# A change to a kernel

A Trainium2 kernel in raw Bass. Each change is traced through the code before it is run; then its result is given, and at the end why.

## The inputs

From the reference program:

~~~python
kernel_name = 'mk_xattn_ffn_d1_seqx_r8_e52e14'
~~~

The reference program's inputs, by name, type and shape:

~~~text
x: float32 [32, 56, 128]
ctx_1024: float32 [32, 1500, 128]
L0_xattn_Wq: float32 [128, 128]
L0_xattn_Wk: float32 [128, 128]
L0_xattn_Wv: float32 [128, 128]
L0_xattn_gru_wih: float32 [384, 128]
L0_xattn_gru_whh: float32 [384, 128]
L0_xattn_gru_bih: float32 [384]
L0_xattn_gru_bhh: float32 [384]
L0_xattn_slot_norm_w: float32 [128]
L0_xattn_input_norm_w: float32 [128]
L0_ffn_router_w: float32 [8, 128]
L0_ffn_w1: float32 [8, 512, 128]
L0_ffn_w2: float32 [8, 128, 512]
~~~

## The kernel

This version passes the check below. Parts that the changes do not touch are left out, as marked.

~~~python
from contextlib import ExitStack
import numpy as np
import concourse.bass as bass
from concourse import mybir
from concourse.alu_op_type import AluOpType as ALU
ACT = mybir.ActivationFunctionType
F32, F16 = mybir.dt.float32, mybir.dt.float16
AX_X = mybir.AxisListType.X
BATCH, SLOTS, D = 32, 56, 128
TOKENS = 1500
TP = 125
TPE = TP + 1
CHUNKS = TOKENS // TP
HALF = CHUNKS // 2
HI, LO = 0, 1
ITERS = 3
PAIR = 8
NPAIR = BATCH // PAIR
GROUP = 2
NG = PAIR // GROUP
GW = GROUP * SLOTS
PW = PAIR * SLOTS
ROWS = 2 * SLOTS
RT = PW // ROWS
STEPS = ITERS * PAIR
GSTEPS = ITERS * NG
RAW = 3
BANK = 512
TILE_TURNS = 2 * BANK // D
CTILES = 2 * CHUNKS // TILE_TURNS
EXPERTS, HIDDEN = 8, 512
HC = HIDDEN // D
CH = EXPERTS * HC
DOWN_LAG = CTILES
HRING = 4
PADW = PW + D - ROWS
WTILES = EXPERTS
SCALE = float(D) ** -0.5
CTX_UP, QK_UP, ATTN_UP, W_UP = 64.0, 64.0, 2.0 ** 15, 64.0
EPS_RMS, EPS_ATTN, EPS_LN = 1e-6, 1e-6, 1e-5
DMA = 16
XDMA_ROWS = 112
def slot_attention_moe(nc, x, ctx, wq, wk, wv, wih, whh, bih, bhh, slot_w, input_w, router, w1, w2, out):
    with ExitStack() as stack:
        def sb(name, shape, dt=F32):
            return stack.enter_context(nc.sbuf_tensor(name, shape, dt))
        def psum(name, shape):
            return stack.enter_context(nc.psum_tensor(name, shape, F32))
        def sem(name):
            return stack.enter_context(nc.semaphore(name))
# ... lines 51 to 74 left out
        x_in = sb("x_in", [ROWS, RT, D])
        acc = sb("acc", [ROWS, RT, D])
        normed = sb("normed", [ROWS, RT, D])
        stats = sb("stats", [ROWS, RT, 6])
        mv = sb("mv", [ROWS, RT, 2])
        row_var = sb("row_var", [ROWS, RT])
        row_rstd = sb("row_rstd", [ROWS, RT])
        ycols = sb("ycols", [128, PW])
        ycols16 = sb("ycols16", [128, 2, PW], F16)
        hidden = sb("hidden", [128, HRING, 2, PADW], F16)
        w1_t = sb("w1_t", [128, 2, EXPERTS, HIDDEN], F16)
        w2_t = sb("w2_t", [128, 2, EXPERTS, HIDDEN], F16)
        router_raw = sb("router_raw", [EXPERTS, D])
        router_t = sb("router_t", [128, EXPERTS])
        early = soft[:, :, :, :].rearrange("p r c k -> p (r c k)")
        stage = early[:, 0:2 * HC * D].rearrange("p (s c d) -> p s c d", s=2, c=HC)
        gru_raw = early[:, 2 * HC * D:2 * HC * D + 6 * D].rearrange("p (g d) -> p g d", d=D)
        wih_t = early[:, 2 * HC * D + 6 * D:2 * HC * D + 9 * D]
        wq_sb = sb("wq_sb", [128, D])
        wk_sb = sb("wk_sb", [128, D])
        wv_sb = sb("wv_sb", [128, D])
        wx_t = sb("wx_t", [128, 3 * D])
        wh_t = sb("wh_t", [128, 3 * D])
        wqk = sb("wqk", [128, D])
        vec_raw = sb("vec_raw", [8, D])
        vec = sb("vec", [128, 8])
        key_scale = sb("key_scale", [128, 1])
        value_scale = sb("value_scale", [128, 1])
        half_rz = sb("half_rz", [128, 2])
        ident = sb("ident", [128, 128])
        ones = sb("ones", [128, 128])
        ident16 = sb("ident16", [128, 128], F16)
# ... lines 107 to 115 left out
        rs_z = sb("rs_z", [ROWS, RT, EXPERTS])
        rs_e = sb("rs_e", [ROWS, RT, EXPERTS])
        rs_p = sb("rs_p", [ROWS, RT, EXPERTS])
        rs_k = sb("rs_k", [ROWS, RT, EXPERTS])
        rs_1 = sb("rs_1", [ROWS, RT, EXPERTS])
        rs_q = sb("rs_q", [ROWS, RT, EXPERTS])
        rs_m = sb("rs_m", [ROWS, RT])
        mix = sb("mix", [ROWS, RT, EXPERTS])
        score_ps = psum("score_ps", [128, 4, 512])
        upd_ps = psum("upd_ps", [128, 2, 512])
        gru_ps = psum("gru_ps", [128, 2, 512])
        Q_COLS, QT_COLS, SSQ_COL = slice(0, D), slice(D, D + GW), slice(D + GW, D + GW + 1)
        consts_ready = sem("consts_ready")
        wq_loaded, wk_loaded, wv_loaded = sem("wq_loaded"), sem("wk_loaded"), sem("wv_loaded")
        vec_loaded, gruw_loaded, router_loaded = sem("vec_loaded"), sem("gruw_loaded"), sem("router_loaded")
        stage_loaded = [sem("stage_loaded0"), sem("stage_loaded1")]
        ctx_loaded = [sem(f"ctx_loaded{r}") for r in range(RAW)]
        x_loaded, out_stored = sem("x_loaded"), sem("out_stored")
        setup_mm, setup_copied = sem("setup_mm"), sem("setup_copied")
        wtile_turned, wtile_copied = sem("wtile_turned"), sem("wtile_copied")
        squared, ssq_ready, ctx_scaled = sem("squared"), sem("ssq_ready"), sem("ctx_scaled")
        rows_hi_ready, rows_ready, ctx_turned = sem("rows_hi_ready"), sem("rows_ready"), sem("ctx_turned")
        cols_turned = [sem(f"cols_turned{b}") for b in range(PAIR)]
        cols_by_dve, cols_by_act = sem("cols_by_dve"), sem("cols_by_act")
        scores_ready, max_ready, shift_ready = sem("scores_ready"), sem("max_ready"), sem("shift_ready")
        exp_ready, den_ready, rden_ready = sem("exp_ready"), sem("den_ready"), sem("rden_ready")
        den_scaled, inv_ready, r_ghn_ready = sem("den_scaled"), sem("inv_ready"), sem("r_ghn_ready")
        soft_ready, attn_hi_ready, attn_ready = sem("soft_ready"), sem("attn_hi_ready"), sem("attn_ready")
        upd_ready, upd_normed = sem("upd_ready"), sem("upd_normed")
        gates_mm, gates_tanh, npre_ready = sem("gates_mm"), sem("gates_tanh"), sem("npre_ready")
        cand_ready, h_ready = sem("cand_ready"), sem("h_ready")
# ... lines 147 to 154 left out
        h_turned, x1_ready, var_ready, rstd_ready = sem("h_turned"), sem("x1_ready"), sem("var_ready"), sem("rstd_ready")
        zeros_ready, pads_filled = sem("zeros_ready"), sem("pads_filled")
        y_hi_ready, y_split = sem("y_hi_ready"), sem("y_split")
        wtile_hi = sem("wtile_hi")
# ... lines 159 to 163 left out
        LN_PER = 3
        LNT_PER = 2 * RT
        assert NG == RT and GW == ROWS
        def ln_tile(t):
            return RT + t + 1
        def tile_done_at(n):
            t, rest = divmod(n - LAG - GROUP - 1, GROUP)
            t -= GSTEPS - NG
            return t if 0 <= t < RT and rest == 0 else None
        def nth(i, per, n):
            return i * per + n
        def wait(eng, semaphore, value):
            eng.wait_ge(semaphore, value)
        def wait_reuse(eng, semaphore, i, per, n):
            if n >= 1:
                eng.wait_ge(semaphore, nth(i, per, n))
        class Chain:
            def __init__(self, eng, semaphore):
                self.eng, self.semaphore, self.base, self.count = eng, semaphore, 0, 0
            def enter(self, base):
                self.base, self.count = base, 0
            def link(self, ins):
                self.count += 1
                ins.then_inc(self.semaphore, 1)
                self.eng.wait_ge(self.semaphore, self.base + self.count)
        PRODUCTS = ((HI, HI), (HI, LO), (LO, HI))
        LAST = GSTEPS - 1
        FIRST_TILES = (RT - 1) * ROWS
        def gate_bank(gs):
            return score_ps[:, 0] if gs == LAST else gru_ps[:, 0]
        LAG = 3
        PREP = PAIR + 2
        EARLY = 2
        QUERIES_AT, TURN_Q_AT = 5 * HC + 1, 6 * HC + 3
        def early_at(n):
            b, rest = divmod(n - STEPS, GROUP)
            return b if 0 <= b < EARLY and rest == 0 else None
        ROUNDS = STEPS + LAG + 1
        def gates_at(n):
            gs, rest = divmod(n - LAG - 1, GROUP)
            return gs if 0 <= gs < GSTEPS and rest == 0 else None
        def slots_at(n):
            return gates_at(n - 1)
        def queries_at(n):
            m, rest = divmod(n + 2, GROUP)
            return m if rest == 0 and NG <= m < GSTEPS else None
        def up_home(n):
            return (score_ps if n % 4 < 2 else upd_ps)[:, n % 2, 0:PW]
        def cand_home(gs):
            return upd_ps[:, gs % 2, 2 * GW:3 * GW]
        def z_cand_home(gs):
            return upd_ps[:, gs % 2, 3 * GW:4 * GW]
        def squares(b):
            return ctx_cols[0:TP, b].rearrange("p h c d -> p (h c d)").bitcast(F32)\
                .rearrange("p (c d) -> p c d", c=CHUNKS)
        def cols_tile(b, t):
            flat = ctx_cols[:, b].rearrange("p h c d -> p (h c d)").bitcast(F32)
            return flat[:, t * BANK:(t + 1) * BANK]
        def raw_uses(b):
            return len(range(b % RAW, PAIR, RAW))
        def batch_of(i, b):
            return i * PAIR + b
        block = stack.enter_context(nc.Block())
        @block.sync
        def _(sp):
            def load_ctx(j, b):
                r = b % RAW
                src = ctx[batch_of(j, b):batch_of(j, b) + 1].rearrange("o (p c) d -> p (o c) d", c=CHUNKS)
                if b >= RAW:
                    wait(sp, rows_ready, nth(j, PAIR, b - RAW + 1))
                elif j > 0:
                    wait(sp, rows_ready, nth(j, PAIR, b + RAW * (raw_uses(b) - 1) + 1 - PAIR))
                sp.dma_start(ctx_raw[0:XDMA_ROWS, r], src[0:XDMA_ROWS]).then_inc(ctx_loaded[r], DMA)
                sp.dma_start(ctx_raw[XDMA_ROWS:TP, r], src[XDMA_ROWS:TP]).then_inc(ctx_loaded[r], DMA)
            def turn_ctx(j, b):
                wait(sp, rows_ready, nth(j, PAIR, b + 1))
                sp.dma_start(ctx_cols[:, b].rearrange("p h c d -> p (h c) d"),
                             ctx_rows[:, b].rearrange("p h c d -> p (h c d)"), transpose=True)\
                    .then_inc(cols_turned[b], DMA)
            def rows_of(t, j):
                return t[j * PAIR:(j + 1) * PAIR].rearrange("(t b) k d -> (b k) t d", b=2)
            load_ctx(0, 0)
            sp.dma_start(x_in[:], rows_of(x, 0)).then_inc(x_loaded, DMA)
            sp.dma_start(wq_sb[:], wq).then_inc(wq_loaded, DMA)
            sp.dma_start(wk_sb[:], wk).then_inc(wk_loaded, DMA)
            sp.dma_start(vec_raw[0:3, :], bih.rearrange("(g d) -> g d", d=D)).then_inc(vec_loaded, DMA)
            sp.dma_start(vec_raw[3:6, :], bhh.rearrange("(g d) -> g d", d=D)).then_inc(vec_loaded, DMA)
            sp.dma_start(vec_raw[6:7, :], slot_w.rearrange("(g d) -> g d", d=D)).then_inc(vec_loaded, DMA)
            sp.dma_start(vec_raw[7:8, :], input_w.rearrange("(g d) -> g d", d=D)).then_inc(vec_loaded, DMA)
            sp.dma_start(wv_sb[:], wv).then_inc(wv_loaded, DMA)
            sp.dma_start(gru_raw[:, 0:3, :], wih.rearrange("(g p) d -> p g d", p=128)).then_inc(gruw_loaded, DMA)
            sp.dma_start(gru_raw[:, 3:6, :], whh.rearrange("(g p) d -> p g d", p=128)).then_inc(gruw_loaded, DMA)
            sp.dma_start(router_raw[:], router).then_inc(router_loaded, DMA)
            load_ctx(0, 1)
            load_ctx(0, 2)
            zeros = hidden[0:128 - TP, :, :, :].rearrange("p r h w -> p (r h w)")[:, 0:2 * CHUNKS * D]
            sp.wait_ge(zeros_ready, 1)
            sp.dma_start(ctx_rows[TP:128].rearrange("p b h c d -> p b (h c d)"),
                         zeros.unsqueeze(1).to_broadcast([128 - TP, PAIR, 2 * CHUNKS * D])).then_inc(pads_filled, DMA)
            def load_weights(t):
                if t >= 2:
                    sp.wait_ge(wtile_turned, t - 1)
                if t < WTILES:
                    src = w1[t].rearrange("(c p) d -> p c d", p=128)
                else:
                    src = w2[t - WTILES].rearrange("d (c p) -> d c p", p=128)
                sp.dma_start(stage[:, t % 2], src).then_inc(stage_loaded[t % 2], DMA)
            load_weights(0)
            load_weights(1)
            for k in range(1, PAIR):
                if k + RAW - 1 < PAIR:
                    load_ctx(0, k + RAW - 1)
                load_weights(2 * k)
                load_weights(2 * k + 1)
            def body(i, more):
                if more:
                    for b in range(RAW):
                        load_ctx(i + 1, b)
                    wait(sp, x1_ready, nth(i, RT, RT))
                    sp.dma_start(x_in[:], rows_of(x, i + 1)).then_inc(x_loaded, DMA)
                    for b in range(PAIR):
                        if b + RAW < PAIR:
                            load_ctx(i + 1, b + RAW)
                        turn_ctx(i + 1, b)
                wait(sp, mixed, nth(i, EXPERTS, EXPERTS))
                sp.dma_start(rows_of(out, i), acc[:]).then_inc(out_stored, DMA)
            sp.wait_ge(pads_filled, DMA)
            for i in range(NPAIR):
                body(i, i < NPAIR - 1)
            sp.wait_ge(out_stored, DMA * (NPAIR + 1))
        @block.tensor
        def _(pe):
            def turn_ctx(j, b, t):
                n = CTILES * b + t
                if t == 0:
                    wait(pe, rows_ready, nth(j, PAIR, b + 1))
                if t == 2:
                    wait_reuse(pe, cols_by_dve, j, PAIR, b + 1)
                else:
                    wait_reuse(pe, cols_by_act, j, 2 * PAIR, 2 * (b - 1) + t + 1)
                bank = upd_ps[:, n % 2, :].bitcast(F16)
                for k in range(TILE_TURNS):
                    part, c = divmod(TILE_TURNS * t + k, CHUNKS)
                    mm = pe.transpose(bank[:, k * D:(k + 1) * D], ctx_rows[:, b, part, c, :], ident16[:, :])
                mm.then_inc(ctx_turned, 1)
            def turn_normed(n):
                wait(pe, normed_ready, n)
                for t in range(RT):
                    mm = pe.transpose(gru_ps[:, 1, t * ROWS:(t + 1) * ROWS], normed[:, t, :],
                                      ident[0:ROWS, 0:ROWS])
                mm.then_inc(normed_turned, RT)
            def turn_slots(i, t):
                wait(pe, h_ready, nth(i, GSTEPS, GSTEPS - NG + t + 1))
                wait_reuse(pe, x1_ready, i, RT, t)
                pe.transpose(gru_ps[0:ROWS, 1, t * D:(t + 1) * D], h[:, t, :], ident[:, :]).then_inc(h_turned, 1)
            def turn_ffn_input(i, t):
                if t == 0:
                    wait(pe, shift_ready, nth(i, STEPS, STEPS))
                wait(pe, normed_ready, nth(i, LNT_PER, ln_tile(t)))
                home = score_ps[:, 2, 0:ROWS] if t == RT - 1 else score_ps[:, 3, t * ROWS:(t + 1) * ROWS]
                pe.transpose(home, normed[:, t, :], ident[0:ROWS, 0:ROWS]).then_inc(normed_turned, 1)
            def queries(i, m):
                g = m % NG
                wait(pe, h_squared, nth(i, GSTEPS, m + 1))
                wait_reuse(pe, qk_ready, i, GSTEPS, m)
                pe.matmul(gru_ps[0:GW, 1, SSQ_COL], h_sq[:, :], ones[:, 0:1], start=True, stop=True)
                pe.matmul(gru_ps[0:GW, 1, Q_COLS], h[:, g, :], wqk[:, :], start=True, stop=True).then_inc(q_mm, 1)
            def first_queries(i):
                wait(pe, h_squared, nth(i, GSTEPS, NG))
                for m in range(NG):
                    pe.matmul(gru_ps[0:GW, 0, m:m + 1], ycols[:, m * GW:(m + 1) * GW], ones[:, 0:1], start=True, stop=True)
                for m in range(NG):
                    mm = pe.matmul(gru_ps[0:GW, 1, m * D:(m + 1) * D], h[:, m, :], wqk[:, :], start=True, stop=True)
                mm.then_inc(q_mm, NG)
            def turn_first_q(i):
                wait(pe, q_ready, nth(i, GSTEPS, NG))
                for m in range(NG):
                    mm = pe.transpose(gru_ps[:, 0, m * GW:(m + 1) * GW], normed[:, m, :], ident[0:GW, 0:GW])
                mm.then_inc(q_turned, NG)
            def turn_q(i, m):
                wait(pe, q_ready, nth(i, GSTEPS, m + 1))
                pe.transpose(gru_ps[:, 1, QT_COLS], q_rows[:, :], ident[0:GW, 0:GW]).then_inc(q_turned, 1)
            def scores(i, s):
                b, g = s % PAIR, (s // GROUP) % NG
# ... lines 348 to 359 left out
                for c in range(CHUNKS):
                    o = (c % HALF) * SLOTS
                    for n, (cp, qp) in enumerate(PRODUCTS):
                        mm = pe.matmul(score_ps[:, 2 * (s % 2) + c // HALF, o:o + SLOTS], ctx_cols[:, b, cp, c, :],
                                       qk[:, g, qp, (b % GROUP) * SLOTS:(b % GROUP + 1) * SLOTS],
                                       start=(n == 0), stop=(n == 2))
                mm.then_inc(scores_ready, 1)
            def update_hi(i, s):
                b, gs = s % PAIR, s // GROUP
# ... lines 369 to 380 left out
            def update_lo(i, s):
                b, gs = s % PAIR, s // GROUP
                wait(pe, attn_ready, nth(i, STEPS, s + 1))
                o = (b % GROUP) * SLOTS
                for c in range(CHUNKS):
                    pe.matmul(upd_ps[:, gs % 2, o:o + SLOTS], ctx_rows[0:TPE, b, HI, c, :],
                              attn[0:TPE, s % 3, LO, c, :], start=False, stop=(c == CHUNKS - 1), skip_group_check=True)
                for c in range(CHUNKS):
                    mm = pe.matmul(upd_ps[:, gs % 2, GW + o:GW + o + SLOTS], ones16[0:TPE, :],
                                   attn[0:TPE, s % 3, LO, c, :], start=False, stop=(c == CHUNKS - 1),
                                   skip_group_check=True)
                mm.then_inc(upd_ready, 1)
            GATE_COLS = [slice(k * GW, (k + 1) * GW) for k in range(4)]
            def gates_of_slots(i, gs):
                if gs == LAST:
                    wait(pe, shift_ready, nth(i, STEPS, STEPS - 1))
                else:
                    wait_reuse(pe, npre_ready, i, GSTEPS, gs)
                for part in range(3):
                    cols = GATE_COLS[part if part < 2 else 3]
                    mm = pe.matmul(gate_bank(gs)[:, cols], wh_t[:, part * D:(part + 1) * D], h[:, gs % NG, :],
                                   start=(part == 0), stop=(part == 2), skip_group_check=True)
                mm.then_inc(last_ghn_mm if gs == LAST else ghn_mm, 1)
            def gates_of_updates(i, gs):
                wait(pe, upd_normed, nth(i, GSTEPS, gs + 1))
                if gs == LAST:
                    wait(pe, last_ghn_ready, nth(i, 1, 1))
                else:
                    wait(pe, ghn_ready, nth(i, LAST, gs + 1))
                for part in range(3):
                    mm = pe.matmul(gate_bank(gs)[:, GATE_COLS[part]], wx_t[:, part * D:(part + 1) * D], upd[:, :],
                                   start=False, stop=True, skip_group_check=True)
                mm.then_inc(gates_mm, 1)
            def up(i, n):
                e, c = divmod(n, HC)
                wait_reuse(pe, hid_ready, i, CH, n - 3)
                for k, (wp, yp) in enumerate(PRODUCTS):
                    mm = pe.matmul(up_home(n), w1_t[:, wp, e, c * D:(c + 1) * D], ycols16[:, yp, :],
                                   start=(k == 0), stop=(k == 2))
                mm.then_inc(up_ready, 1)
            def down(i, n):
                e, c = divmod(n, HC)
                wait(pe, hid_ready, nth(i, CH, n + 1))
                if c == 0:
                    wait_reuse(pe, mixed, i, EXPERTS, e - 1)
                for t in range(RT):
                    for k, (hp, wp) in enumerate(PRODUCTS):
                        mm = pe.matmul(score_ps[:, 2 + e % 2, t * D:(t + 1) * D],
                                       hidden[:, n % HRING, hp, t * ROWS:t * ROWS + D],
                                       w2_t[:, wp, e, c * D:(c + 1) * D], start=(c == 0 and t == 0 and k == 0),
                                       stop=(c == HC - 1 and k == 2), skip_group_check=True)
                mm.then_inc(down_ready, 1)
            pe.wait_ge(consts_ready, 1)
            pe.wait_ge(vec_loaded, 4 * DMA)
            pe.transpose(gru_ps[:, 0, 0:8], vec_raw[:, :], ident[0:8, 0:8]).then_inc(setup_mm, 1)
            pe.wait_ge(wq_loaded, DMA)
            pe.wait_ge(wk_loaded, DMA)
            pe.matmul(score_ps[:, 0, 0:D], wq_sb[:, :], wk_sb[:, :], start=True, stop=True).then_inc(setup_mm, 1)
            turn_normed(RT)
            pe.wait_ge(gruw_loaded, 2 * DMA)
            for side in range(2):
                for g in range(3):
                    mm = pe.transpose(score_ps[:, 1 + side, g * D:(g + 1) * D], gru_raw[:, 3 * side + g, :], ident[:, :])
                mm.then_inc(setup_mm, 1)
            pe.wait_ge(router_loaded, DMA)
            pe.transpose(score_ps[:, 3, 0:EXPERTS], router_raw[:, :], ident[0:EXPERTS, 0:EXPERTS]).then_inc(setup_mm, 1)
            pe.wait_ge(wv_loaded, DMA)
            pe.wait_ge(setup_copied, 5)
            pe.matmul(score_ps[:, 0, 0:3 * D], wv_sb[:, :], wih_t[:, :], start=True, stop=True).then_inc(setup_mm, 1)
            pe.wait_ge(setup_copied, 6)
            pe.wait_ge(pads_filled, DMA)
            for k in range(1, PREP):
                if 0 <= k - 2 < PAIR:
                    turn_ctx(0, k - 2, 2)
                for t in (2 * k - 2, 2 * k - 1):
                    if t < 2 * WTILES:
                        pe.wait_ge(stage_loaded[t % 2], DMA * (t // 2 + 1))
                        if t >= 4:
                            pe.wait_ge(wtile_copied, t - 3)
                        for c in range(HC):
                            mm = pe.transpose(score_ps[:, t % 4, c * D:(c + 1) * D], stage[:, t % 2, c, :], ident[:, :])
                        mm.then_inc(wtile_turned, 1)
                if k - 1 < PAIR:
                    turn_ctx(0, k - 1, 0)
                    turn_ctx(0, k - 1, 1)
                if k == 3:
                    first_queries(0)
                if k == 6:
                    turn_first_q(0)
            pe.wait_ge(wtile_copied, 2 * WTILES)
            scores(0, 0)
            def body(i, more):
                for n in range(STEPS - 1):
                    gs, m = gates_at(n), queries_at(n)
                    if gs is not None:
                        gates_of_slots(i, gs)
# ... lines 477 to 502 left out
                turn_slots(i, 2)
                turn_slots(i, 3)
                turn_ffn_input(i, 1)
                turn_ffn_input(i, 2)
                for t in range(RT):
                    if t == 0:
                        wait(pe, cols_ready, nth(i, LN_PER, 2))
                    if t == RT - 1:
                        turn_ffn_input(i, RT - 1)
                        wait(pe, cols_ready, nth(i, LN_PER, 3))
                    mm = pe.matmul(gru_ps[0:ROWS, 0, t * EXPERTS:(t + 1) * EXPERTS],
                                   ycols[:, t * ROWS:(t + 1) * ROWS], router_t[:, :], start=True, stop=True)
                mm.then_inc(logits_ready, 1)
                if i == 0:
                    pe.wait_ge(wtile_copied, 2 * WTILES)
                wait(pe, y_split, nth(i, 2, 2))
                for n in range(CH + DOWN_LAG):
                    if n < CH:
                        up(i, n)
                    if n >= DOWN_LAG:
                        down(i, n - DOWN_LAG)
                    if more and n == 4 * HC + 2:
                        turn_normed(nth(i + 1, LNT_PER, RT))
                    if more and n == QUERIES_AT:
                        first_queries(i + 1)
                    if more and n == TURN_Q_AT:
                        turn_first_q(i + 1)
                if more:
                    scores(i + 1, 0)
                    wait(pe, mixed, nth(i, EXPERTS, EXPERTS))
            for i in range(NPAIR):
                body(i, i < NPAIR - 1)
        EXP_TANH = "exp_and_others"
        @block.scalar
        def _(act):
            def square_ctx(j, b):
                wait(act, ctx_loaded[b % RAW], nth(j, 2 * DMA * raw_uses(b), 2 * DMA * (b // RAW + 1)))
                nc.scalar.activation(squares(b), ctx_raw[0:TP, b % RAW], ACT.Square, scale=1.0 / CTX_UP)\
                    .then_inc(squared, 1)
            def rows_hi(j, b):
                wait(act, ctx_scaled, nth(j, PAIR, b + 1))
                nc.scalar.copy(ctx_rows[0:TP, b, HI], ctx_raw[0:TP, b % RAW]).then_inc(rows_hi_ready, 1)
            def copy_turned(j, b, t):
                wait(act, ctx_turned, nth(j, CTILES * PAIR, CTILES * b + t + 1))
                nc.scalar.copy(cols_tile(b, t), upd_ps[:, (CTILES * b + t) % 2, :]).then_inc(cols_by_act, 1)
            def copy_cols(dst, bank, n):
                wait(act, normed_turned, n)
                nc.scalar.copy(dst, bank[:, 0:PW]).then_inc(cols_ready, 1)
            def square_h(i, m):
                wait(act, h_ready, nth(i, GSTEPS, m - NG + 1))
                wait_reuse(act, q_mm, i, GSTEPS, m)
                nc.scalar.activation(h_sq[:, :], h[:, m % NG, :], ACT.Square).then_inc(h_squared, 1)
            def sum_of_squares(i, m):
                wait(act, q_mm, nth(i, GSTEPS, m + 1))
                nc.scalar.activation(h_ms[:, :], gru_ps[0:GW, 1, SSQ_COL], ACT.Identity, bias=h_eps[:, :], scale=1.0)\
                    .then_inc(h_ms_ready, 1)
            def scale_q(i, m):
                wait(act, h_rstd_ready, nth(i, GSTEPS, m + 1))
                nc.scalar.activation(q_rows[:, :], gru_ps[0:GW, 1, Q_COLS], ACT.Copy, scale=h_rstd[:, :])\
                    .then_inc(q_ready, 1)
            def qk_hi(i, m):
                wait(act, q_turned, nth(i, GSTEPS, m + 1))
                nc.scalar.activation(qk[:, m % NG, HI, :], gru_ps[:, 1, QT_COLS], ACT.Copy, scale=key_scale[:, :])\
                    .then_inc(qk_hi_ready, 1)
            def first_square_h(i):
                nc.scalar.activation(ycols[:, :], hflat, ACT.Square).then_inc(h_squared, NG)
            def first_sum_of_squares(i):
                wait(act, q_mm, nth(i, GSTEPS, NG))
                nc.scalar.activation(first_ms[:, :], gru_ps[0:GW, 0, 0:NG], ACT.Identity, bias=h_eps[:, :], scale=1.0)\
                    .then_inc(h_ms_ready, NG)
            def scale_first_q(i):
                wait(act, h_rstd_ready, nth(i, GSTEPS, NG))
                for m in range(NG):
                    ins = nc.scalar.activation(normed[:, m, :], gru_ps[0:GW, 1, m * D:(m + 1) * D], ACT.Copy,
                                               scale=first_rstd[:, m:m + 1])
                ins.then_inc(q_ready, NG)
            def first_qk_hi(i):
                wait(act, q_turned, nth(i, GSTEPS, NG))
                nc.scalar.activation(qk[:, :, HI, :], gru_ps[:, 0, 0:PW].rearrange("p (g w) -> p g w", g=NG), ACT.Copy,
                                     scale=key_scale[:, :]).then_inc(qk_hi_ready, NG)
# ... lines 583 to 587 left out
            for k in range(1, PREP):
# ... lines 589 to 594 left out
                for t in (2 * k - 2, 2 * k - 1):
                    if t < 2 * WTILES:
                        act.wait_ge(wtile_turned, t + 1)
                        w = w1_t if t < WTILES else w2_t
                        nc.scalar.mul(w[:, HI, t % WTILES, :], score_ps[:, t % 4, :], W_UP).then_inc(wtile_hi, 1)
                if k - 1 < PAIR:
                    copy_turned(0, k - 1, 1)
# ... lines 602 to 610 left out
            def gate_tanh(i, gs):
                wait(act, gates_mm, nth(i, GSTEPS, gs + 1))
                wait_reuse(act, z_ready, i, GSTEPS, gs)
                for part in range(2):
                    nc.scalar.activation(gates[:, part * GW:(part + 1) * GW],
                                         gate_bank(gs)[:, part * GW:(part + 1) * GW], ACT.Tanh,
                                         bias=half_rz[:, part:part + 1], scale=0.5).then_inc(gates_tanh, 1)
            def gate_of_state(i, gs):
                wait(act, gates_tanh, nth(i, 2 * GSTEPS, 2 * gs + 2))
                wait_reuse(act, h_ready, i, GSTEPS, gs - 1)
                nc.scalar.activation(z_gate[:, gs % 2, :], gates[:, GW:2 * GW], ACT.Identity, bias=half_col[:, :],
                                     scale=0.5).then_inc(z_ready, 1)
            def candidate(i, gs):
                wait(act, npre_ready, nth(i, GSTEPS, gs + 1))
                nc.scalar.activation(cand_home(gs), npre[:, :], ACT.Tanh, bias=vec[:, 2:3]).then_inc(cand_ready, 1)
            def attn_hi(i, s):
                wait(act, soft_ready, nth(i, STEPS, s + 1))
                wait_reuse(act, upd_ready, i, STEPS, s - 2)
                nc.scalar.copy(attn[0:TP, s % 3, HI], soft[0:TP, s % 4]).then_inc(attn_hi_ready, 1)
            def halve_ghn(i, gs):
                if gs == LAST:
                    wait(act, last_ghn_mm, nth(i, 1, 1))
                else:
                    wait(act, ghn_mm, nth(i, LAST, gs + 1))
                nc.scalar.activation(gate_bank(gs)[:, 3 * GW:4 * GW], gate_bank(gs)[:, 3 * GW:4 * GW], ACT.Identity,
                                     bias=half_bhn[:, :], scale=0.5)\
                    .then_inc(last_ghn_ready if gs == LAST else ghn_ready, 1)
            def exponentials(i, n):
                wait(act, shift_ready, nth(i, STEPS, n + 1))
                nc.scalar.activation(soft[0:TP, n % 4], soft[0:TP, n % 4], ACT.Exp, scale=1.0 / QK_UP)\
                    .then_inc(exp_ready, 1)
            def body(i, more):
# ... lines 643 to 690 left out
                def hid_hi(n):
                    wait(act, gelu_ready, nth(i, CH, n + 1))
                    wait_reuse(act, down_ready, i, CH, n - HRING + 1)
                    nc.scalar.copy(hidden[:, n % HRING, HI, 0:PW], up_home(n)).then_inc(hid_hi_ready, 1)
                for n in range(CH):
                    wait(act, up_ready, nth(i, CH, n + 1))
# ... lines 697 to 726 left out
        def _(pool):
            chain = Chain(pool, pool_order)
            CTX_LINKS, LN_LINKS = 2, 1
            PRO = 4 + CTX_LINKS * PAIR + LN_LINKS
            PER = CTX_LINKS * PAIR + LN_LINKS + LN_LINKS * RT
            def root_ctx(j, b):
                r = b % 2
                wait(pool, ssq_ready, nth(j, PAIR, b + 1))
                chain.link(nc.gpsimd.tensor_tensor(ctx_ms[0:TP, r], ssq[0:TP, r], ssq_eps[0:TP, :], ALU.add))
                chain.link(nc.gpsimd.tensor_tensor(ctx_rstd[0:TP, r], ctx_ms[0:TP, r], mhalf[0:TP, :], ALU.pow))
            def multiply_ctx(b):
                rows = ctx_raw[0:TP, b % RAW]
                nc.gpsimd.tensor_tensor(rows, rows, ctx_rstd[0:TP, b % 2].unsqueeze(2).to_broadcast([TP, CHUNKS, D]),
                                        ALU.mult).then_inc(ctx_scaled, 1)
            def scale_ctx(j, b):
                root_ctx(j, b)
                multiply_ctx(b)
            def rstd_rows(n):
                wait(pool, var_ready, n)
                chain.link(nc.gpsimd.tensor_tensor(row_var[:, :], mv[:, :, 1], var_eps[:, :], ALU.add))
                nc.gpsimd.tensor_tensor(row_rstd[:, :], row_var[:, :], mhalf[0:ROWS, 0:RT], ALU.pow)\
                    .then_inc(rstd_ready, RT)
            def rstd_tile(i, t):
                wait(pool, var_ready, nth(i, LNT_PER, ln_tile(t)))
                chain.link(nc.gpsimd.tensor_tensor(row_var[:, t:t + 1], mv[:, t, 1:2], var_eps[:, 0:1], ALU.add))
                nc.gpsimd.tensor_tensor(row_rstd[:, t:t + 1], row_var[:, t:t + 1], mhalf[0:ROWS, 0:1], ALU.pow)\
                    .then_inc(rstd_ready, 1)
            def rstd_h(i, m):
                wait(pool, h_ms_ready, nth(i, GSTEPS, m + 1))
                nc.gpsimd.tensor_tensor(h_rstd[:, :], h_ms[:, :], mhalf[0:GW, 0:1], ALU.pow).then_inc(h_rstd_ready, 1)
            def first_rstd_h(i):
                wait(pool, h_ms_ready, nth(i, GSTEPS, NG))
                nc.gpsimd.tensor_tensor(first_rstd[:, :], first_ms[:, :], mhalf[0:GW, 0:NG], ALU.pow)\
                    .then_inc(h_rstd_ready, NG)
            chain.link(nc.gpsimd.memset(ones[:, :], 1.0))
            chain.link(nc.gpsimd.affine_select(out=ident[:, :], in_=ones[:, :], compare_op=ALU.is_equal, fill=0.0,
                                               base=0, pattern=[[-1, 128]], channel_multiplier=1))
            nc.gpsimd.memset(half_col[:, :], 0.5)
            nc.gpsimd.memset(h_eps[:, :], D * EPS_RMS)
            nc.gpsimd.memset(ssq_eps[:, :], D * EPS_RMS / CTX_UP ** 2)
            nc.gpsimd.memset(var_eps[:, :], EPS_LN)
            for e in range(EXPERTS):
                nc.gpsimd.memset(rank[:, :, e], float(EXPERTS - e))
            chain.link(nc.gpsimd.memset(mhalf[:, :], -0.5))
            chain.link(nc.gpsimd.tensor_copy(ident16[:, :], ident[:, :]))
            nc.gpsimd.tensor_copy(ones16[:, :], ones[:, :]).then_inc(consts_ready, 1)
            nc.gpsimd.memset(hidden[:, :, :, :].rearrange("p r h w -> p (r h w)"), 0.0).then_inc(zeros_ready, 1)
            rstd_rows(RT)
            for b in range(PAIR):
                scale_ctx(0, b)
                if b == 4:
                    first_rstd_h(0)
            def keep_slots(i, gs):
                wait(pool, z_ready, nth(i, GSTEPS, gs + 1))
                nc.gpsimd.tensor_tensor(zh[:, gs % 2, :], z_gate[:, gs % 2, :], h[:, gs % NG, :], ALU.mult)\
                    .then_inc(zh_ready, 1)
            def attn_lo(i, s):
                wait(pool, attn_hi_ready, nth(i, STEPS, s + 1))
                nc.gpsimd.tensor_tensor(attn[0:TP, s % 3, LO], soft[0:TP, s % 4], attn[0:TP, s % 3, HI],
                                        ALU.subtract).then_inc(attn_ready, 1)
            def body(i, more):
                chain.enter(PRO + i * PER)
                for n in range(STEPS - 1):
                    if queries_at(n) is not None:
                        rstd_h(i, queries_at(n))
                    if slots_at(n) is not None:
                        keep_slots(i, slots_at(n))
                    if n >= 2:
                        attn_lo(i, n - 2)
                    if n >= 1:
                        s = n - 1
                        wait(pool, rden_ready, nth(i, STEPS, s + 1))
                        a = soft[0:TP, s % 4]
                        nc.gpsimd.tensor_tensor(a, a, rden[0:TP, s % 2].unsqueeze(2).to_broadcast([TP, CHUNKS, SLOTS]),
                                                ALU.mult).then_inc(soft_ready, 1)
                keep_slots(i, LAST - 2)
                attn_lo(i, STEPS - 3)
                attn_lo(i, STEPS - 2)
                attn_lo(i, STEPS - 1)
                rstd_tile(i, 0)
                if more:
                    root_ctx(i + 1, 0)
                keep_slots(i, LAST - 1)
                keep_slots(i, LAST)
                for t in range(1, RT):
                    rstd_tile(i, t)
                if more:
                    wait(pool, normed_ready, nth(i, LNT_PER, ln_tile(RT - 1)))
                    multiply_ctx(0)
                if more:
                    for e in range(1, EXPERTS):
                        scale_ctx(i + 1, e)
                        if e == EXPERTS - 2:
                            first_rstd_h(i + 1)
                        if e == 2:
                            rstd_rows(nth(i + 1, LNT_PER, RT))
# ... lines 823 to 825 left out
        def _(dve):
            chain = Chain(dve, dve_order)
            LN_LINKS, ROUTER_LINKS = 1, 17
            PRO = 2 + LN_LINKS
            PER = LN_LINKS + LN_LINKS * RT + ROUTER_LINKS
            def sum_squares(j, b):
                wait(dve, squared, nth(j, PAIR, b + 1))
                wait_reuse(dve, ctx_scaled, j, PAIR, b - 1)
                nc.vector.tensor_reduce(ssq[0:TP, b % 2], squares(b), AX_X, ALU.add).then_inc(ssq_ready, 1)
            def rows_lo(j, b):
                wait(dve, rows_hi_ready, nth(j, PAIR, b + 1))
                nc.vector.tensor_tensor(ctx_rows[0:TP, b, LO], ctx_raw[0:TP, b % RAW], ctx_rows[0:TP, b, HI],
                                        ALU.subtract).then_inc(rows_ready, 1)
            def copy_turned(j, b):
                wait(dve, ctx_turned, nth(j, CTILES * PAIR, CTILES * b + 1))
                nc.vector.tensor_copy(cols_tile(b, 0), upd_ps[:, (CTILES * b) % 2, :]).then_inc(cols_by_dve, 1)
            def row_stats(src):
                for t in range(RT):
                    ins = nc.vector.bn_stats(stats[:, t, :], src[:, t, :])
                chain.link(ins)
                nc.vector.memset(spare[:, :], 0.0)
                for t in range(RT):
                    ins = nc.vector.bn_aggr(mv[:, t, :], stats[:, t, :])
                ins.then_inc(var_ready, RT)
            def normalize(src, n):
                wait(dve, rstd_ready, n)
                for t in range(RT):
                    ins = nc.vector.tensor_scalar(normed[:, t, :], src[:, t, :], mv[:, t, 0:1], row_rstd[:, t:t + 1],
                                                  ALU.subtract, ALU.mult)
                ins.then_inc(normed_ready, RT)
            def add_slots(i, t):
                wait(dve, h_turned, nth(i, RT, t + 1))
                if t == 0:
                    wait(dve, out_stored, nth(i, DMA, DMA))
                nc.vector.tensor_tensor(acc[:, t, :], gru_ps[0:ROWS, 1, t * D:(t + 1) * D], x_in[:, t, :], ALU.add)\
                    .then_inc(x1_ready, 1)
                wait(dve, x1_ready, nth(i, RT, t + 1))
                chain.link(nc.vector.bn_stats(stats[:, t, :], acc[:, t, :]))
                nc.vector.memset(spare[:, :], 0.0)
                nc.vector.bn_aggr(mv[:, t, :], stats[:, t, :]).then_inc(var_ready, 1)
            def norm_tile(i, t):
                wait(dve, rstd_ready, nth(i, LNT_PER, ln_tile(t)))
                nc.vector.tensor_scalar(normed[:, t, :], acc[:, t, :], mv[:, t, 0:1], row_rstd[:, t:t + 1],
                                        ALU.subtract, ALU.mult).then_inc(normed_ready, 1)
            def qk_lo(i, m):
                wait(dve, qk_hi_ready, nth(i, GSTEPS, m + 1))
                nc.vector.scalar_tensor_tensor(out=qk[:, m % NG, LO, :], in0=gru_ps[:, 1, QT_COLS],
                                               scalar=key_scale[:, :], in1=qk[:, m % NG, HI, :],
                                               op0=ALU.mult, op1=ALU.subtract).then_inc(qk_ready, 1)
            def first_qk_lo(i):
                wait(dve, qk_hi_ready, nth(i, GSTEPS, NG))
                nc.vector.scalar_tensor_tensor(out=qk[:, :, LO, :],
                                               in0=gru_ps[:, 0, 0:PW].rearrange("p (g w) -> p g w", g=NG),
                                               scalar=key_scale[:, :], in1=qk[:, :, HI, :],
                                               op0=ALU.mult, op1=ALU.subtract).then_inc(qk_ready, NG)
# ... lines 881 to 893 left out
            dve.wait_ge(setup_mm, 2)
            nc.vector.tensor_scalar(wqk[:, :], score_ps[:, 0, 0:D], vec[:, 6:7], None, ALU.mult).then_inc(setup_copied, 1)
            dve.wait_ge(x_loaded, DMA)
            row_stats(x_in)
            sum_squares(0, 0)
            normalize(x_in, RT)
            dve.wait_ge(setup_mm, 3)
            nc.vector.tensor_copy(wih_t[:, :], score_ps[:, 1, 0:3 * D]).then_inc(setup_copied, 1)
            dve.wait_ge(setup_mm, 4)
            nc.vector.tensor_copy(wh_t[:, :], score_ps[:, 2, 0:3 * D]).then_inc(setup_copied, 1)
            dve.wait_ge(setup_mm, 5)
            nc.vector.tensor_copy(router_t[:, :], score_ps[:, 3, 0:EXPERTS]).then_inc(setup_copied, 1)
            dve.wait_ge(setup_mm, 6)
            nc.vector.tensor_scalar(wx_t[:, :], score_ps[:, 0, 0:3 * D], value_scale[:, :], None, ALU.mult)\
# ... lines 908 to 925 left out
            def wide(a):
                return a.unsqueeze(2).to_broadcast([ROWS, RT, EXPERTS])
            def router_probs(i):
                logits = gru_ps[0:ROWS, 0, 0:RT * EXPERTS].rearrange("p (t e) -> p t e", e=EXPERTS)
                wait(dve, logits_ready, nth(i, 1, 1))
                chain.link(nc.vector.tensor_reduce(rs_m[:], logits, AX_X, ALU.max))
                nc.vector.tensor_tensor(rs_z[:], logits, wide(rs_m[:]), ALU.subtract).then_inc(router_shift, 1)
                wait(dve, router_exp, nth(i, 1, 1))
                chain.link(nc.vector.tensor_reduce(rs_m[:], rs_e[:], AX_X, ALU.add))
                chain.link(nc.vector.reciprocal(rs_m[:], rs_m[:]))
                chain.link(nc.vector.tensor_tensor(rs_p[:], rs_e[:], wide(rs_m[:]), ALU.mult))
            def largest(src, dst):
                chain.link(nc.vector.tensor_reduce(rs_m[:], src[:], AX_X, ALU.max))
                chain.link(nc.vector.tensor_tensor(rs_k[:], src[:], wide(rs_m[:]), ALU.is_equal))
                chain.link(nc.vector.tensor_tensor(rs_k[:], rs_k[:], rank[:], ALU.mult))
                chain.link(nc.vector.tensor_reduce(rs_m[:], rs_k[:], AX_X, ALU.max))
                chain.link(nc.vector.tensor_tensor(dst[:], rs_k[:], wide(rs_m[:]), ALU.is_equal))
            def second_largest():
                chain.link(nc.vector.scalar_tensor_tensor(out=rs_q[:], in0=rs_1[:], scalar=-2.0, in1=rs_p[:],
                                                          op0=ALU.mult, op1=ALU.add))
                largest(rs_q, rs_z)
            def mix_weights():
                chain.link(nc.vector.tensor_tensor(mix[:], rs_1[:], rs_z[:], ALU.add))
                chain.link(nc.vector.scalar_tensor_tensor(out=mix[:], in0=mix[:], scalar=1.0 / W_UP, in1=rs_p[:],
                                                          op0=ALU.mult, op1=ALU.mult))
            def banks(n):
                return score_ps[0:TP, 2 * (n % 2):2 * (n % 2) + 2, 0:HALF * SLOTS].rearrange("p h (c k) -> p h c k", k=SLOTS)
            def den_home(s, k):
                o = HALF * SLOTS + k * CHUNKS
                return score_ps[0:TP, 2 * ((s + 1) % 2) + 1, o:o + CHUNKS]
            def maxima(i, n):
                wait(dve, scores_ready, nth(i, STEPS, n + 1))
                nc.vector.tensor_reduce(top[0:TP, n % 2], banks(n), AX_X, ALU.max).then_inc(max_ready, 1)
            def subtract_maxima(i, n):
                wait(dve, max_ready, nth(i, STEPS, n + 1))
                wait_reuse(dve, attn_ready, i, STEPS, n - 3)
                tops = top[0:TP, n % 2].rearrange("p (h c) -> p h c", h=2).unsqueeze(3).to_broadcast([TP, 2, HALF, SLOTS])
                nc.vector.tensor_tensor(soft[0:TP, n % 4].rearrange("p (h c) k -> p h c k", h=2), banks(n), tops,
                                        ALU.subtract).then_inc(shift_ready, 1)
            def slot_sums(i, s):
                wait(dve, exp_ready, nth(i, STEPS, s + 1))
                nc.vector.tensor_reduce(den_home(s, 0), soft[0:TP, s % 4], AX_X, ALU.add).then_inc(den_ready, 1)
            def lower_sums(i, s):
                wait(dve, den_ready, nth(i, STEPS, s + 1))
                nc.vector.tensor_scalar(den_home(s, 1), den_home(s, 0), 1.0 / ATTN_UP, None, ALU.mult)\
                    .then_inc(den_scaled, 1)
            def invert_sums(i, s):
                wait(dve, den_scaled, nth(i, STEPS, s + 1))
                wait_reuse(dve, soft_ready, i, STEPS, s - 1)
                nc.vector.reciprocal(rden[0:TP, s % 2], den_home(s, 1)).then_inc(rden_ready, 1)
            def divide_by_sums(i, s):
                wait(dve, rden_ready, nth(i, STEPS, s + 1))
                a = soft[0:TP, s % 4]
                nc.vector.tensor_tensor(a, a, rden[0:TP, s % 2].unsqueeze(2).to_broadcast([TP, CHUNKS, SLOTS]),
                                        ALU.mult).then_inc(soft_ready, 1)
# ... lines 981 to 993 left out
            def scale_candidate(i, gs):
                wait(dve, cand_ready, nth(i, GSTEPS, gs + 1))
                nc.vector.scalar_tensor_tensor(out=z_cand_home(gs), in0=z_gate[:, gs % 2, :], scalar=1.0,
                                               in1=cand_home(gs), op0=ALU.subtract, op1=ALU.mult)\
                    .then_inc(cand_scaled, 1)
            def new_slots(i, gs):
                wait(dve, cand_scaled, nth(i, GSTEPS, gs + 1))
                wait(dve, zh_ready, nth(i, GSTEPS, gs + 1))
                nc.vector.tensor_tensor(h[:, gs % NG, :], zh[:, gs % 2, :], z_cand_home(gs), ALU.subtract)\
                    .then_inc(h_ready, 1)
            def divide_update(i, gs):
                wait(dve, upd_ready, nth(i, STEPS, GROUP * (gs + 1)))
                nc.vector.reciprocal(inv_sum[:, :], upd_ps[:, gs % 2, GW:2 * GW]).then_inc(inv_ready, 1)
                wait(dve, inv_ready, nth(i, GSTEPS, gs + 1))
                if gs == LAST:
                    wait(dve, gates_mm, nth(i, GSTEPS, gs))
                nc.vector.tensor_tensor(upd[:, :], upd_ps[:, gs % 2, 0:GW], inv_sum[:, :], ALU.mult)\
                    .then_inc(upd_normed, 1)
            def body(i, more):
# ... lines 1013 to 1072 left out
                for n in range(CH + HC):
                    e, c = divmod(n, HC)
                    if 1 <= n <= CH:
                        k = n - 1
                        wait(dve, hid_hi_ready, nth(i, CH, k + 1))
                        nc.vector.tensor_tensor(hidden[:, k % HRING, LO, 0:PW], up_home(k),
                                                hidden[:, k % HRING, HI, 0:PW], ALU.subtract).then_inc(hid_ready, 1)
                    if e >= 1 and c == 3:
                        wait(dve, down_ready, nth(i, CH, HC * e))
                        if e >= 2:
                            wait(dve, mixed, nth(i, EXPERTS, e - 1))
# ... lines 1084 to 1110 left out
_INS = ['x', 'ctx_1024', 'L0_xattn_Wq', 'L0_xattn_Wk', 'L0_xattn_Wv', 'L0_xattn_gru_wih', 'L0_xattn_gru_whh',
        'L0_xattn_gru_bih', 'L0_xattn_gru_bhh', 'L0_xattn_slot_norm_w', 'L0_xattn_input_norm_w',
        'L0_ffn_router_w', 'L0_ffn_w1', 'L0_ffn_w2']
_OUT = ((32, 56, 128), 'float32')
def kernel(**inputs):
# ... lines 1116 to 1121 left out
    for name in _INS:
        a = _np.ascontiguousarray(inputs[name])
        arrays[f"in_{name}_dram"] = a
        args.append(nc.dram_tensor(f"in_{name}_dram", a.shape, _mybir.dt.from_np(a.dtype), kind="ExternalInput").ap())
    dt = _mybir.dt.from_np(_np.dtype(_OUT[1]))
    args.append(nc.dram_tensor("out_0_dram", _OUT[0], dt, kind="ExternalOutput").ap())
# ... lines 1128 to 1131 left out
~~~

## The check

Each version is built for the chip and then run in the instruction-level simulator with its race detector on. The run must end, and the outputs must be finite and agree with the reference within bounds. A version can fail by a data race, a semaphore race, a deadlock, NaN or inf, wrong values, a read of memory that it has not written, or a refusal by the build. The simulator fills memory that was never written with NaN and refuses most reads of bytes that still belong to an earlier tile. The race detector takes semaphore waits and drains, with what follows from them, as order. Queue order serves between TensorE's matmuls and transposes, except in the row-tile case below; on another engine it does not order a compute instruction's write after an earlier compute instruction's read, whatever the distance. It also counts as data races, when nothing orders them, two engines on one PSUM bank and 32-partition quadrant, reads included; two matmuls from different row tiles of one tiling mode into one bank and quadrant; and two Pool instructions in which different Q7 cores both read or both write the same 16 partitions, the cores being counted from each operand's start partition. A wait on an engine's compute instruction covers its earlier compute instructions. Most reads of SBUF or PSUM bytes last written under another tensor's name are refused, padding included.

## Change 1, to the kernel above

~~~diff
--- before.py
+++ after.py
@@ -87,7 +87,10 @@
         router_raw = sb("router_raw", [EXPERTS, D])
         router_t = sb("router_t", [128, EXPERTS])
         early = soft[:, :, :, :].rearrange("p r c k -> p (r c k)")
-        stage = early[:, 0:2 * HC * D].rearrange("p (s c d) -> p s c d", s=2, c=HC)
+        spare_stage = hidden[:, :, :, :].rearrange("p r h w -> p (r h w)").bitcast(F32)
+        stage = [early[:, s * HC * D:(s + 1) * HC * D].rearrange("p (c d) -> p c d", c=HC) for s in range(2)]
+        stage += [spare_stage[:, s * HC * D:(s + 1) * HC * D].rearrange("p (c d) -> p c d", c=HC) for s in range(2)]
+        STAGES = len(stage)
         gru_raw = early[:, 2 * HC * D:2 * HC * D + 6 * D].rearrange("p (g d) -> p g d", d=D)
         wih_t = early[:, 2 * HC * D + 6 * D:2 * HC * D + 9 * D]
         wq_sb = sb("wq_sb", [128, D])
@@ -128,7 +131,7 @@
         consts_ready = sem("consts_ready")
         wq_loaded, wk_loaded, wv_loaded = sem("wq_loaded"), sem("wk_loaded"), sem("wv_loaded")
         vec_loaded, gruw_loaded, router_loaded = sem("vec_loaded"), sem("gruw_loaded"), sem("router_loaded")
-        stage_loaded = [sem("stage_loaded0"), sem("stage_loaded1")]
+        stage_loaded = [sem(f"stage_loaded{s}") for s in range(4)]
         ctx_loaded = [sem(f"ctx_loaded{r}") for r in range(RAW)]
         x_loaded, out_stored = sem("x_loaded"), sem("out_stored")
         setup_mm, setup_copied = sem("setup_mm"), sem("setup_copied")
@@ -261,20 +264,24 @@
             sp.dma_start(ctx_rows[TP:128].rearrange("p b h c d -> p b (h c d)"),
                          zeros.unsqueeze(1).to_broadcast([128 - TP, PAIR, 2 * CHUNKS * D])).then_inc(pads_filled, DMA)
             def load_weights(t):
-                if t >= 2:
-                    sp.wait_ge(wtile_turned, t - 1)
+                if t >= STAGES:
+                    sp.wait_ge(wtile_turned, t - STAGES + 1)
                 if t < WTILES:
                     src = w1[t].rearrange("(c p) d -> p c d", p=128)
                 else:
                     src = w2[t - WTILES].rearrange("d (c p) -> d c p", p=128)
-                sp.dma_start(stage[:, t % 2], src).then_inc(stage_loaded[t % 2], DMA)
+                sp.dma_start(stage[t % STAGES], src).then_inc(stage_loaded[t % STAGES], DMA)
             load_weights(0)
             load_weights(1)
+            sp.wait_ge(pads_filled, DMA)
+            load_weights(2)
+            load_weights(3)
             for k in range(1, PAIR):
                 if k + RAW - 1 < PAIR:
                     load_ctx(0, k + RAW - 1)
-                load_weights(2 * k)
-                load_weights(2 * k + 1)
+                if 2 * k + 3 < 2 * WTILES:
+                    load_weights(2 * k + 2)
+                    load_weights(2 * k + 3)
             def body(i, more):
                 if more:
                     for b in range(RAW):
@@ -287,7 +294,6 @@
                         turn_ctx(i + 1, b)
                 wait(sp, mixed, nth(i, EXPERTS, EXPERTS))
                 sp.dma_start(rows_of(out, i), acc[:]).then_inc(out_stored, DMA)
-            sp.wait_ge(pads_filled, DMA)
             for i in range(NPAIR):
                 body(i, i < NPAIR - 1)
             sp.wait_ge(out_stored, DMA * (NPAIR + 1))
@@ -454,11 +460,11 @@
                     turn_ctx(0, k - 2, 2)
                 for t in (2 * k - 2, 2 * k - 1):
                     if t < 2 * WTILES:
-                        pe.wait_ge(stage_loaded[t % 2], DMA * (t // 2 + 1))
+                        pe.wait_ge(stage_loaded[t % STAGES], DMA * (t // STAGES + 1))
                         if t >= 4:
                             pe.wait_ge(wtile_copied, t - 3)
                         for c in range(HC):
-                            mm = pe.transpose(score_ps[:, t % 4, c * D:(c + 1) * D], stage[:, t % 2, c, :], ident[:, :])
+                            mm = pe.transpose(score_ps[:, t % 4, c * D:(c + 1) * D], stage[t % STAGES][:, c, :], ident[:, :])
                         mm.then_inc(wtile_turned, 1)
                 if k - 1 < PAIR:
                     turn_ctx(0, k - 1, 0)
@@ -515,6 +521,7 @@
                 mm.then_inc(logits_ready, 1)
                 if i == 0:
                     pe.wait_ge(wtile_copied, 2 * WTILES)
+                    pe.wait_ge(zeros_ready, 2)
                 wait(pe, y_split, nth(i, 2, 2))
                 for n in range(CH + DOWN_LAG):
                     if n < CH:
@@ -776,6 +783,8 @@
                 scale_ctx(0, b)
                 if b == 4:
                     first_rstd_h(0)
+            pool.wait_ge(wtile_turned, 2 * WTILES)
+            nc.gpsimd.memset(hidden[:, :, :, PW:PADW], 0.0).then_inc(zeros_ready, 1)
             def keep_slots(i, gs):
                 wait(pool, z_ready, nth(i, GSTEPS, gs + 1))
                 nc.gpsimd.tensor_tensor(zh[:, gs % 2, :], z_gate[:, gs % 2, :], h[:, gs % NG, :], ALU.mult)\
~~~

### Trace

1. The hunks in order.
- Views: `stage` becomes a list of four [128, 4, 128] F32 views, two in `early` (that is, `soft`) and two in a bitcast of `hidden`. `STAGES` is 4.
- `stage_loaded`: four semaphores instead of two.
- SP: `load_weights` indexes by `t % STAGES` and waits for `wtile_turned` at t - 3. A `pads_filled` wait now stands before tiles 2 and 3. The k loop loads tiles 2k+2 and 2k+3. The `pads_filled` wait before the bodies is gone.
- PE setup: `stage_loaded` and `stage` indices change.
- PE body: `zeros_ready` >= 2 is added at i == 0.
- Pool: it waits for `wtile_turned` >= 16, then clears `hidden[:, :, :, PW:PADW]` and increments `zeros_ready`.

2. Sizes. PADW = 448 + 128 - 112 = 464. A partition of `hidden` holds 4·2·464 = 3712 F16 elements, which is 7424 bytes or 1856 F32 values. The new views take F32 0:512 and 512:1024, so they end at byte 4096, inside the tensor. The bitcast follows a rearrange that merges contiguous dims, the form that `squares` also has, and 3712 is even. The `early` views still end at F32 1024, where `gru_raw` begins. No SBUF is added. `hidden` is created before the view lines, and the bytes keep the tensor name `hidden` for writer and reader.

3. Shapes. `w1[t].rearrange("(c p) d -> p c d", p=128)` gives [128, 4, 128], and the w2 source gives [128, 4, 128] too. Both match `stage[t % STAGES]`. `stage[t % STAGES][:, c, :]` is [128, 128] F32 with `ident` in F32, as the transpose had before. TensorE reads SBUF and writes PSUM, so the operands stay legal.

4. Can tile 2 land in `hidden` while the zeros are still in use? The first memset covers all of `hidden` and increments `zeros_ready` to 1. SP runs `sp.wait_ge(zeros_ready, 1)` before the pads DMA, which reads partitions 0 to 2, F16 columns 0:3072. That overlaps both new slots. The Trainium skill says that two DMAs on one queue are not ordered and that the full completion count must be waited for. The added `sp.wait_ge(pads_filled, DMA)` does that before `load_weights(2)`. With a single DMA incrementing `pads_filled`, 16 means all of it landed. The memset against the tile 2 write is ordered by the same SP path.

5. Load coverage. Before the loop: 0, 1, 2, 3. At k = 1, 5 < 16, so tiles 4 and 5. At k = 4, tiles 10 and 11. At k = 6, 15 < 16, so tiles 14 and 15. At k = 7, 17 fails and nothing loads. Each of the 16 tiles is loaded once.

6. Slot reuse. Tile 4 waits for `wtile_turned` >= 1, so tile 0 has been turned out of slot 0. Tile 6 waits for 3, so tile 2 has left slot 2. Tile 15 waits for 12, so tile 11 has left slot 3. The increment sits on the last transpose of each tile, and a wait on it covers the earlier ones.

7. Semaphore values. PE waits for `stage_loaded[t % 4]` >= 16·(t//4 + 1): tile 0 gives 16, tile 6 gives 32 on semaphore 2, tile 15 gives 64 on semaphore 3. Could two loads in flight share one semaphore and fill each other's count? Tile t + 4 is issued only after tile t was turned, and PE turned it only after the full count. Each semaphore therefore has one load in flight.

8. Is there a cycle from loading ahead? At SP step k the tile waits are for counts 2k-1 and 2k. The old code loaded 2k and 2k+1 with waits t - 1, also 2k-1 and 2k. The blocking counts are identical while the tiles delivered are two later. PE at step k turns 2k-2 and 2k-1: at k = 2 it needs tiles 2 and 3, loaded before the loop; at k = 5, tiles 8 and 9, issued at SP step 3; at k = 8, tiles 14 and 15, issued at SP step 6. SP step 6 waits for counts 11 and 12, reached in PE step 6, which needs tiles 10 and 11 from SP step 4. The context load at SP step 4 waits for `rows_ready` 4, and PE step 4 also needs that count. No backward edge appears.

9. The new SP wait on `pads_filled` needs `zeros_ready`, which Pool raises after constants alone, and Pool does that before `rstd_rows`. `x_in` and contexts 0 to 2 are issued before it. It cannot wait on itself. The removed wait before the bodies is subsumed, since the same queue has already passed it.

10. Do the PSUM banks remain guarded? Tiles 0 to 3 write `score_ps` banks 0 to 3 after `pe.wait_ge(setup_copied, 6)`. From tile 4 on, `wtile_copied` >= t - 3 frees the bank. Those lines are unchanged, and earlier loads do not bypass them.

11. The padding. Slots 2 and 3 cover F16 columns 0:2048 of the flattened row, so several of the pad strips 448:464 hold weight bits. `down` at t = 3 reads 336:464, so it reads a strip. Who cleans it? Pool runs `pool.wait_ge(wtile_turned, 2 * WTILES)` and then the strip memset over all 8 strips and 128 partitions. All transposes reading `hidden` have ended, and the loads and the pads DMA precede them through `stage_loaded` and SP's wait. The earlier memset also precedes through that path, so the two Pool writes are ordered.

12. PE waits for `zeros_ready` >= 2 at i == 0 before the first `up` and `down`. So strip writes precede strip reads. Columns 0:448 of each ring slot come from ACT's copy and DVE's subtract before `hid_ready`. Later bodies write only 0:PW, so the strips stay zero.

13. ACT's first `hid_hi` overwrites old stage bytes. It needs `up_ready`, which PE raises after all tile transposes and after the `zeros_ready` wait. DVE's LO write waits for `hid_hi_ready`. The WAR hazard on `hidden` is closed on both engines.

14. Could SP's wait for `zeros_ready` >= 1 be met by the second increment? That one needs `wtile_turned` 16, which needs loads that SP issues after its wait. Only the first can meet it, and PE's wait for 2 needs both.

15. Does Pool's added wait block work that the tiles need? Pool has already issued `scale_ctx(0, 0..7)` and `first_rstd_h(0)`. PE reaches tile 15 at k = 8 with those; `keep_slots` and `attn_lo` serve rounds after `scores(0, 0)`, behind all turns. The memset carries no chain link, so PRO and PER hold. Its output is F16 in SBUF, with a partition dim and three free dims, and starts at partition 0.

16. Does reuse of slots 0 and 1 by `soft` still hold? The first `soft` write follows `scores_ready`, which follows every transpose on PE and `wtile_copied` 16.

17. The omitted parts of ACT and DVE setup and of the bodies are not shown; no printed line suggests another use of `stage` or of zeros in `hidden`. The riskiest new access is `down` reading pad strips that held weights, closed by the strip memset and `pe.wait_ge(zeros_ready, 2)`. The next is tile 2's load over the zeros, closed by SP's `pads_filled` wait. No fault remains on the printed lines, so the forecast is a pass.

Verdict before the run: it passes the check (chance of passing: 90 in 100).

### Result

The version passed the check.

## Why change 1 passed

A near version produced NaN or inf:

~~~text
NonfiniteError: hidden has 31 nan elements, 0.189208984375%
~~~

From that version to this one:

~~~diff
--- before.py
+++ after.py
@@ -522,4 +522,5 @@
                 if i == 0:
                     pe.wait_ge(wtile_copied, 2 * WTILES)
+                    pe.wait_ge(zeros_ready, 2)
                 wait(pe, y_split, nth(i, 2, 2))
                 for n in range(CH + DOWN_LAG):
@@ -783,4 +784,6 @@
                 if b == 4:
                     first_rstd_h(0)
+            pool.wait_ge(wtile_turned, 2 * WTILES)
+            nc.gpsimd.memset(hidden[:, :, :, PW:PADW], 0.0).then_inc(zeros_ready, 1)
             def keep_slots(i, gs):
                 wait(pool, z_ready, nth(i, GSTEPS, gs + 1))
~~~

The risk is bytes of `hidden` that change owner twice. Stages 2 and 3 cover F16 elements 0:2048 of each flattened row of 3712. Four of the eight pad strips (`PW:PADW`, 448:464) lie there, and weight loads replace their zeros. `down` reads `t * ROWS:t * ROWS + D`, which at t = 3 is 336:464, strip included, while the copies into `hidden` fill only `0:PW`.

The strips are cleared again after `pool.wait_ge(wtile_turned, 2 * WTILES)`, and `pe.wait_ge(zeros_ready, 2)` holds the first `down` behind that clear.

The near version lacks exactly these lines. Its message counts 31 NaN at 0.189208984375%, so 16384 elements, the size of one 128 by 128 operand of `down`. Likely this is a t = 3 slice: its strip has 128 · 16 elements, half of them low halves of F32 weights, and about 1 in 32 random 16-bit patterns is an F16 NaN, so about 32.

The deciding rule, from the code and the message: every byte a matmul reads must be finite, padding too. Strip columns feed only output partitions 112 to 127, beyond `ROWS`, so harm to the output is unlikely on a chip (not run; the mixing lines are left out).

The trace in hindsight. The forecast was right. Step 11 decided it, with step 12: the strips hold weight bits, `down` reads them, and the second memset and the wait repair that. The four strips at 448, 912, 1376 and 1840 bear out "several of the pad strips". Step 13 passes from `up_ready` to `hid_hi` over the left-out gelu lines, and step 17 rests on unseen setup and body lines. The pass settles both for the simulator, along with the deadlock question of steps 8 and 15.

To carry over. When a buffer whose zero padding is written once at setup is lent out as staging, check that the padding is cleared after the last staging read, and that the first reader of the padding waits for that clear.
